# A change to a kernel

A Trainium2 kernel in raw Bass. Each change is traced through the code before it is run; then its result is given, and at the end why.

## The inputs

From the reference program:

~~~python
kernel_name = 'mk_perceiver_d2_seqx_r2_e4c3b0'
~~~

The reference program's inputs, by name, type and shape:

~~~text
x: float32 [1, 512, 512]
ctx_1024: float32 [1, 8192, 512]
mask_BxS2_bk0: bool [1, 8192]
mask_Bx1xSxS2_ik1: int32 [1, 1, 512, 8192]
L0_xattn_Wq: float32 [512, 512]
L0_xattn_bq: float32 [512]
L0_xattn_Wkv: float32 [1024, 512]
L0_xattn_bkv: float32 [1024]
L0_xattn_qn_w: float32 [32]
L0_xattn_qn_b: float32 [32]
L0_xattn_kn_w: float32 [32]
L0_xattn_kn_b: float32 [32]
L0_xattn_Wo: float32 [512, 512]
L0_xattn_bo: float32 [512]
L0_attn_w_qkv: float32 [512, 1536]
L0_attn_b_qkv: float32 [1536]
L0_attn_w_out: float32 [512, 512]
L0_attn_b_out: float32 [512]
L0_ffn_router: float32 [512, 8]
L0_ffn_W1: float32 [8, 512, 2048]
L0_ffn_W2: float32 [8, 2048, 512]
L1_xattn_Wq: float32 [512, 512]
L1_xattn_bq: float32 [512]
L1_xattn_Wk: float32 [512, 512]
L1_xattn_bk: float32 [512]
L1_xattn_Wv: float32 [512, 512]
L1_xattn_bv: float32 [512]
L1_xattn_Wo: float32 [512, 512]
L1_xattn_bo: float32 [512]
L1_attn_cantor_coords: float32 [1024]
L1_attn_Wq: float32 [512, 512]
L1_attn_Wk: float32 [512, 512]
L1_attn_Wv: float32 [512, 512]
L1_attn_Wo: float32 [512, 512]
L1_attn_bo: float32 [512]
L1_ffn_Wg: float32 [512, 8]
L1_ffn_W1: float32 [8, 512, 1024]
L1_ffn_W2: float32 [8, 1024, 512]
~~~

## The kernel

This version passes the check below. Parts that the changes do not touch are left out, as marked.

~~~python
from contextlib import ExitStack
import numpy as np
import concourse.bass as bass
from concourse import mybir
F32 = mybir.dt.float32
F32R = mybir.dt.float32r
BF16 = mybir.dt.bfloat16
I32 = mybir.dt.int32
U8 = mybir.dt.uint8
ALU = mybir.AluOpType
ACT = mybir.ActivationFunctionType
AX = mybir.AxisListType.X
S = 512
# ... lines 14 to 21 left out
class Queue:
    def __init__(self, sem):
        self.sem, self.n, self.items, self.seen = sem, 0, [], {}
    def wait(self, *toks):
        for tok in toks:
            if tok is None:
                continue
            if isinstance(tok, list):
                self.wait(*tok)
                continue
            sem, val = tok
            if self.seen.get(sem.num, 0) < val:
                self.seen[sem.num] = val
                self.items.append(lambda e, sem=sem, val=val: e.wait_ge(sem, val))
    def own(self):
        if self.n:
            self.wait((self.sem, self.n))
    def run(self, f):
        self.items.append(f)
    def sig(self, f):
        self.n += 1
        sem = self.sem
        self.items.append(lambda e: f(e).then_inc(sem, 1))
        return (sem, self.n)
    def dma(self, chan, out, in_):
# ... lines 47 to 49 left out
        self.items.append(lambda e: e.dma_start(out, in_).then_inc(sem, 16))
        return (sem, chan.n)
class PoolQueue(Queue):
    def sig(self, f):
        self.own()
        return Queue.sig(self, f)
def program(nc, A, upto=6):
    ctx = ExitStack()
    with ctx:
# ... lines 59 to 74 left out
        PS = ctx.enter_context(nc.psum_tensor("PS", [128, 8, 512], F32))
        def sem(name):
            return ctx.enter_context(nc.semaphore(name))
        PE, AC, DV, SP = (Queue(sem(n)) for n in ("s_pe", "s_act", "s_dve", "s_sp"))
# ... lines 79 to 91 left out
        def count_of(count_ap, count_tok):
            regs = {}
            for q in queues:
                q.wait(count_tok)
                q.own()
# ... lines 97 to 102 left out
        def repeat(regs, body):
            saved = [(q.sem, q.n, q.seen, q.items) for q in queues]
            banks, rings = list(fb), dict(ring)
# ... lines 106 to 153 left out
        X = at("X", 0, [128, 4, S])
# ... lines 155 to 160 left out
        fb = [[] for _ in range(8)]
        def dv_chain(*ops):
            for f in ops:
                DV.own()
# ... lines 165 to 167 left out
        def rsqrt(v, y, n, eps, mult=1.0, q=None, tmp=None):
# ... lines 169 to 175 left out
            for _ in range(3):
# ... lines 177 to 182 left out
                else:
                    ops.append(lambda e: e.scalar_tensor_tensor(out=y, in0=b, scalar=1.5, in1=y, op0=ALU.add, op1=ALU.mult))
            for f in ops:
                q.own()
                tok = q.sig(f)
            return tok
        BS = small("BS", [128, 4, 6])
        MV = small("MV", [128, 4, 2])
        RS = small("RS", [128, 4])
        def stats(t):
            DV.own()
            return DV.sig(lambda e: e.bn_stats(BS[:, t, :], X[:, t, :]))
        def norm_scale(tx, q):
            DV.wait(tx)
            for t in range(4):
                tb = DV.sig(lambda e, t=t: e.bn_aggr(MV[:, t, :], BS[:, t, :]))
            q.wait(tb)
            return rsqrt(MV[:, :, 1], RS[:, :], 4, 1e-5, 1.0, q, RT)
        def layernorm(XN, tr, free):
            DV.wait(tr, free)
            return [DV.sig(lambda e, t=t: e.tensor_scalar(XN[:, t, :], X[:, t, :], MV[:, t, 0:1], RS[:, t:t + 1],
                                                          ALU.subtract, ALU.mult)) for t in range(4)]
        def transposed(XN, txn, XH, XL, banks, free):
            PE.wait(t_cf)
            out = []
            for k in range(4):
# ... lines 209 to 214 left out
                th = AC.sig(lambda e, k=k: e.activation(XH[:, k, :], PS[:, banks[k], :], ACT.Copy))
# ... lines 216 to 219 left out
                out.append(tl)
            return out
        def split(src, hi, lo, tsrc, free=None, eng=None):
            AC.wait(tsrc, free)
            th = AC.sig(lambda e: e.activation(hi, src, ACT.Copy))
# ... lines 225 to 305 left out
        def centered(raw, hi, lo, banks, tok, later=False):
# ... lines 307 to 333 left out
        def out_weights(w, b, to, free, got):
# ... lines 335 to 341 left out
            def part(k):
                AC.wait(got["w"])
                th = AC.sig(lambda e: e.activation(hi[:, k, :], raw[:, k, :], ACT.Copy))
                DV.wait(th, got["w"])
                got["wo"].append(DV.sig(lambda e: e.tensor_tensor(lo[:, k, :], raw[:, k, :], hi[:, k, :].bitcast(F32), ALU.subtract)))
                if b is not None:
                    DV.wait(got["b"])
                    DV.sig(lambda e: e.tensor_tensor(X[:, k, :], X[:, k, :], BO[:], ALU.add))
            return [load] + [lambda k=k: part(k) for k in range(4)]
        def attend(first, nch, steps, goal, start, scores, turned, stat, flag, side, between=(), before=0, every=1,
# ... lines 352 to 356 left out
            st = {"n": 0, "banks": 2, "free": [list(fb[4]) + start, list(fb[5]) + start]}
            pt_free = [list(start) for _ in PT]
            pa_free = [list(start) for _ in PA]
            exps, pa_tok, mb_free, m_tok, row_tok, e_tok, out = {}, {}, [None], {}, {}, {}, {}
            acc = {"o": list(fb[6]) + start, "l": list(fb[7]) + start}
            def slot():
                if parts[0] == nch * NH and st["banks"] == 2:
                    st["free"] += [list(fb[i]) for i in range(4)]
# ... lines 365 to 369 left out
            def maxima(h):
                g, i = divmod(h, 4)
                mx = MX[:, i, 0:nmx].rearrange("p (t k) -> p t k", t=4)
                DV.own()
# ... lines 374 to 397 left out
            def max_rows(g):
# ... lines 399 to 406 left out
                tok = AC.sig(lambda e: e.activation(MROW[:], PS[0:16, bank, :], ACT.Copy))
# ... lines 408 to 424 left out
            def add_pair(G, i):
# ... lines 426 to 429 left out
                pt_free[r0].append(tok)
                pt_free[r1].append(tok)
            def products(G):
# ... lines 433 to 438 left out
                for i in range(4):
                    r = (4 * G + i) % len(PT)
                    tok = PE.sig(lambda e, i=i, r=r: e.matmul(
                        PS[32 * i:32 * i + 32, 6, q0:q1], stat(4 * g + i, jj), PT[r][:, q0 - s0:q1 - s0],
                        start=jj == 0, stop=jj == NJ - 1, tile_position=(0, 32 * i), skip_group_check=True))
# ... lines 444 to 446 left out
            def totals(G):
# ... lines 448 to 454 left out
                for i in range(4):
# ... lines 456 to 461 left out
                    tok = PE.sig(lambda e, i=i, src=src: e.matmul(
                        PS[32 * i:32 * i + 32, 7, q0:q1], ONE[:, 0:32], src[:, q0 - s0:q1 - s0],
                        start=jj == (1 if pairs else 0), stop=last, tile_position=(0, 32 * i), skip_group_check=True))
                    if pairs:
                        pa_free[a] = [tok]
                    else:
                        pt_free[r].append(tok)
                if last:
                    finish("l", g, tok)
            def finish(which, g, tok):
                bank, dst = (6, OS) if which == "o" else (7, LR)
                if first:
                    AC.wait(tok, start if g == 0 else None)
                    f = 1.0 if flag is None else flag
                    tok = AC.sig(lambda e: e.activation(dst[:, g, :], PS[:, bank, :], ACT.Copy, scale=f))
                else:
# ... lines 478 to 480 left out
                    DV.own()
# ... lines 482 to 484 left out
            def rescale(g):
                DV.wait(e_tok[g], ring.get("eb"))
                s, bank = slot()
                for i in range(4):
                    h, q = 4 * g + i, 32 * i
                    DV.wait(ring.get("eb"))
                    DV.own()
# ... lines 492 to 500 left out
                DV.own()
# ... lines 502 to 505 left out
            def normal(g, c):
                DV.wait(out["o", g], out["l", g], ring.get("rec"))
                DV.own()
                tok = dv_chain(lambda e: e.reciprocal(REC[:, c], LR[:, g, c]),
                               lambda e: e.tensor_tensor(REC[:, c], REC[:, c], OS[:, g, c], ALU.mult))
                def rest():
                    out.setdefault(g, []).append(split(REC[:, c], OTH[g][:, c], OTL[g][:, c], tok))
                return rest
            parts, heads, pend = [0], [0], []
            def do_part():
                h, c = divmod(parts[0], nch)
                scores(h, c)
                parts[0] += 1
                if c == nch - 1:
                    maxima(h)
                    if h % 4 == 3:
                        pend.append([h // 4, 2])
            def due():
                if pend:
                    pend[0][1] -= 1
                    if pend[0][1] <= 0:
                        max_rows(pend.pop(0)[0])
            between = list(between)
            for _ in range(before):
                between.pop(0)()
            k = 0
            while parts[0] < min(goal(-1), nch * NH):
                do_part()
                if between and k % every == 0:
                    between.pop(0)()
                if k % 2:
                    due()
                side(-1000 + k)
                k += 1
            for f in between:
                f()
            while pend:
                due()
            NG = 4 * NJ
            later, lag = [], 3 if pairs else 1
            for G in range(NG + lag + 1):
                want = min(goal(G), nch * NH)
                m = max(0, want - parts[0])
                cut = [(m * i + 3) // 4 for i in range(5)]
                def some(i):
                    for _ in range(cut[i], cut[i + 1]):
                        do_part()
                if G < NG:
                    one(G, 0)
                some(0)
                if G < NG:
                    one(G, 1)
                some(1)
                if 1 <= G <= NG:
                    products(G - 1)
                if G < NG:
                    one(G, 2)
                some(2)
                if G < NG:
                    one(G, 3)
                some(3)
                for f in later:
                    f()
                later = []
                if pairs and G < NG and G % 2:
                    for i in range(4):
                        add_pair(G, i)
                if pairs and G >= 3 and G % 2 == 0 and (G - 3) // 2 < NG // 2:
                    totals(G - 3)
                if not pairs and 1 <= G <= NG:
                    totals(G - 1)
                due()
                for g in range(3):
                    d = G - NJ * (g + 1) - lag
                    w = 64 if pairs else 128
                    if 0 <= d < 512 // w:
                        later.append(normal(g, slice(w * d, w * d + w)))
                side(G)
            for t in range(4):
                later.append(normal(3, slice(128 * t, 128 * t + 128)))
                if t:
                    later.pop(0)()
            later.pop(0)()
            for i, b in enumerate((4, 5, 0, 1, 2, 3)[:st["banks"]]):
                fb[b] = st["free"][i]
            fb[6], fb[7] = acc["o"], acc["l"]
            return out
# ... lines 593 to 615 stand in the diff
               at("WORC", Z + 72 * KB, [128, 4, S]))
        def cross(first, tqs, tkd, tvs, mk, tmk, tr4, start, flag, side, between=(), tiles_after=0, add=None, end=None, before=0, every=1):
            ks_free, ks_tok, kp_free, kp_tok = [None] * 3, {}, [None] * 2, {}
            def gate():
                for q in (DV, AC, PO):
                    q.wait(start)
            def load_stack(h):
                r = h % 3
                SP.wait(ks_free[r], tkd, start if h < 3 else None)
                for n, hl in enumerate((0, 1, 0)):
                    tok = SP.dma(chan(f"ks{r}"), KS[r][32 * n:32 * n + 32, :], KD[hl, 32 * h:32 * h + 32, :])
                ks_tok[h] = tok
            def load_tiles(c):
                r, g, k0 = c % 2, c // 4, 512 * (c % 4)
                SP.wait(kp_free[r], start if c < 2 else None)
                for n, hl in enumerate((0, 1, 0)):
                    SP.dma(chan(f"kp{r}"), KP[r][32 * n:32 * n + 32, :, :],
                           KD[hl, 128 * g:128 * g + 128, k0:k0 + 512].rearrange("(h d) n -> d h n", d=HD))
                kp_tok[c] = SP.dma(chan(f"kp{r}"), KP[r][96:100, :, :], R4[:, k0:k0 + 512].unsqueeze(1).broadcast_to([4, 4, 512]))
            def scores(h, c):
                n = 8 * h + c
                t, half = divmod(c, 2)
                b = 2 * (n % 2)
                PE.wait(tqs, ks_tok[h], fb[b], fb[b + 1])
                for i in range(2):
                    k0 = 1024 * half + 512 * i
                    tok = PE.sig(lambda e, i=i, k0=k0: e.matmul(
                        PS[:, b + i, :], QS[0:96, h, 128 * t:128 * t + 128], KS[h % 3][:, k0:k0 + 512],
                        start=True, stop=True))
                DV.wait(tok, tmk, ring.get(("jk", n % 2)))
                ps = PS[:, b:b + 2, :].rearrange("p a n -> p (a n)")
                ring["jk", n % 2] = dt = DV.sig(lambda e: e.tensor_tensor_reduce(
                    JK[n % 2][:], ps, mk(t, half), 1.0, -3e38, ALU.add, ALU.max, MX[:, h % 4, c:c + 1]))
                fb[b] = fb[b + 1] = [dt]
                if c == 7:
                    ks_free[h % 3] = tok
                    if end is not None:
                        end[:] = [tok, dt]
                    if h + 3 < NH:
                        load_stack(h + 3)
            def turned(h, j, bank):
                c = 4 * (h // 4) + j // 4
                r, k0 = c % 2, 128 * (j % 4)
                PE.wait(kp_tok[c])
                if add is None:
                    tok = PE.sig(lambda e: e.matmul(PS[:, bank, :], KP[r][:, h % 4, k0:k0 + 128], QS[0:100, h, :],
                                                    start=True, stop=True))
                else:
                    tok = PE.sig(lambda e: add(
                        e, e.matmul(PS[:, bank, :], KP[r][:, h % 4, k0:k0 + 128], QS[0:100, h, :],
                                    start=True, stop=not add.more), j, PS[:, bank, :]))
                if h % 4 == 3 and j % 4 == 3:
                    kp_free[r] = tok
                    if c + 2 < 16:
                        load_tiles(c + 2)
                return tok
            load_stack(0)
            if callable(tmk):
                tmk = tmk()
            load_stack(1)
            load_stack(2)
            loaded, between = [], list(between)
            if len(between) > tiles_after:
                between.insert(tiles_after, lambda: room.__setitem__(0, True))
            if before:
                between.insert(before, gate)
                before += 1
            else:
                gate()
            room = [False]
            def side2(G):
                if not loaded and (room[0] or not between or G >= 0):
                    loaded.append(0)
                    SP.wait((PE.sem, PE.n), tr4() if callable(tr4) else tr4)
                    load_tiles(0)
                    load_tiles(1)
                side(G)
            def goal(G):
                if G < 0:
                    return 38
                return 38 + 2 * (G + 1)
            return attend(first, 8, range(16), goal, start, scores, turned,
                          lambda h, j: V[:, j, h, :], flag, side2, between, before, every)
# ... lines 699 to 740 left out
        t_x = SP.dma(chan("x"), X[:], A["x"].rearrange("(t p) d -> p t d", p=128))
# ... lines 742 to 758 left out
        def head_norm(rows, lh, ll, wh, wl, tw, bias, tb, ws, bs, write, between=None):
# ... lines 760 to 763 left out
            for i in range(2):
# ... lines 765 to 776 left out
                DV.own()
                ring["sq", i] = tr = DV.sig(lambda e, i=i: e.tensor_reduce(
                    SU[:, 16 * i:16 * i + 16], SQ[:, i, :].rearrange("p (h d) -> p h d", d=HD), AX, ALU.add))
                if between:
                    between(i)
# ... lines 782 to 791 left out
            def turn():
# ... lines 793 to 805 left out
                th = AC.sig(lambda e: e.activation(KHL[:, r, 0], FUL[:], ACT.Copy))
# ... lines 807 to 811 left out
                tails.append(tail)
            scales.append(scale)
            turns.append(turn)
# ... lines 815 to 839 left out
        def context(hb, tct, C, src=CT, lo=None):
            r, q = hb % 2, C[hb]
            AC.wait(tct, ring.get(("ch", q)))
            th = AC.sig(lambda e: e.activation(CH[q][:], src[:, r], ACT.Copy))
# ... lines 844 to 847 left out
        def value_parts(hb, i, tch, twv, tbv, tvs, C, bank=None):
# ... lines 849 to 851 left out
            def part(m):
# ... lines 853 to 865 left out
                tvs.append(tv)
# ... lines 867 to 870 left out
        def key_write(hb, tkd, KHL=KHL):
            def f(r, th, tl):
# ... lines 873 to 877 left out
                tkd.append(tok)
            return f
        def project0(twk, tbk, twv, tbv, blocks, tct, tch, C, now, hooks):
            tkd, tvs, left = [], [], []
            todo = [(hb, i) for hb in range(8) for i in range(2)]
            for hb in range(8):
# ... lines 884 to 887 left out
                def between(i, hb=hb):
# ... lines 889 to 894 left out
                head_norm(tch[hb], lambda k, i: ch[:, k, 128 * i:128 * i + 128],
                          lambda k, i: cl[:, k, 128 * i:128 * i + 128],
                          lambda k: WKH[:, k, :], lambda k: WKL[:, k, :], twk, BC[:, 0, :], tbk,
                          HN[:, 2:3], HN[:, 3:4], key_write(hb, tkd), between)
# ... lines 899 to 960 left out
        for t in range(4):
            tok = stats(t)
# ... lines 963 to 989 left out
        def cross0(first, tqs, tkd, tvs, left, tr4):
# ... lines 991 to 996 left out
            todo = list(range(64)) if upto >= 4 else []
# ... lines 998 to 1062 left out
        between = []
        if upto >= 4:
# ... lines 1065 to 1067 left out
            between = [active[1], ordering[0], lambda: l1.update(ord=ordering[1]())]
        t_x = out_project(got["wo"], heads, WOC, between)
# ... lines 1070 to 1117 left out
        def project_stack(c, g, bank, dst, txt, tw, bias, tb, free):
# ... lines 1119 to 1126 left out
            DV.own()
# ... lines 1128 to 1139 left out
        def self_attend(w, bqk, bv, wo, bo, local, tx, ends):
# ... lines 1141 to 1145 left out
            txn = layernorm(XN1, norm_scale(tx, DV), ends)
# ... lines 1147 to 1169 left out
            tk = list(stack(KT, KSS, (0, 1, 0), "kst", tk, free))
            for g in range(4):
                tq = project_stack("q", g, 4 + g % 4, QTS, txt, tw["q"], bq, tb, None)
            tq = list(stack(QTS, QS, (0, 0, 1), "qst", tq, tw["q"]))
            tv = []
            for j in range(4):
# ... lines 1176 to 1187 left out
                tv.append(tok)
# ... lines 1189 to 1264 left out
        def choose(regs, x, ways):
# ... lines 1266 to 1281 left out
            own = [chan(f"x{i}") for i in range(3)]
            was = [(q.items, q.sem, q.n, q.seen) for q in qs]
            inner = []
            for _, body in ways:
                for q, c, (_, _, _, seen) in zip(qs, own, was):
                    q.items, q.sem, q.n, q.seen = [], c.sem, c.n, dict(seen)
                body()
                inner.append([(q.items, q.n) for q in qs])
            toks = []
            for i, (q, c, (items, sm, n, seen)) in enumerate(zip(qs, own, was)):
# ... lines 1292 to 1296 left out
                toks.append((c.sem, c.n))
            return toks
        def experts(layer, tx, ends, hooks, redo=None):
# ... lines 1300 to 1316 left out
            def prep1(s, q2=DV):
                r, q = s % 3, s % 2
                AC.wait(fw[1, s], w1_free[q])
                th = AC.sig(lambda e: e.activation(W1H[q][:], W1R[r][:], ACT.Copy))
                q2.wait(th, fw[1, s], w1_free[q])
                w1t[s] = q2.sig(lambda e: e.tensor_tensor(W1L[q][:], W1R[r][:], W1H[q][:].bitcast(F32), ALU.subtract))
            def prep2(s, a=2, d=1):
                r, q = s % 3, s % 2
                AC.wait(fw[2, s], w2_free[q])
                ta = AC.sig(lambda e: e.activation(W2H[q][:, 0:a, :], W2R[r][:, 0:a, :], ACT.Copy))
# ... lines 1327 to 1344 left out
            txn = layernorm(XNF, norm_scale(tx, DV), ends)
# ... lines 1346 to 1350 left out
            for k, b in enumerate(banks):
# ... lines 1352 to 1360 left out
                else:
                    fb[b] = [q.sig(lambda e, k=k, b=b: e.activation(XTF[:, k, :], PS[:, b, :], ACT.Copy))]
            PE.wait(fb[0], fb[1])
            for k in range(4):
                PE.wait(fb[banks[k]])
                tok = PE.sig(lambda e, k=k: e.matmul(PS[32 * k:32 * k + 32, 0, :], RWT[:, k, :], XTF[:, k, :], start=True,
                                                     stop=True, tile_position=(0, 32 * k), skip_group_check=True))
            AC.wait(tok)
            tok = AC.sig(lambda e: e.activation(HF[0][:], PS[:, 0, :], ACT.Copy))
# ... lines 1370 to 1414 left out
            def select(x):
                r = x % 2
                DV.wait(sel_free[r])
                DV.own()
                for t in range(4):
                    sel_t[r] = DV.sig(lambda e, t=t: e.tensor_scalar(SEL[r][:, t, :], slots, PM[:, t, x:x + 1], None, ALU.is_equal))
            def table(x):
# ... lines 1422 to 1429 left out
                DV.own()
# ... lines 1431 to 1459 left out
            def places(*which):
                ops = []
                for i in which:
# ... lines 1463 to 1474 left out
                    ops.append(lambda e, i=i: e.tensor_copy(SLI[:, :, i], SLF[:, :, i]))
                return dv_chain(*ops)
            def turn(base, tcn, hooks):
# ... lines 1478 to 1490 left out
                def tokens(x):
                    for c in range(2):
# ... lines 1493 to 1501 left out
                        th = AC.sig(lambda e, n=n, ps=ps: e.activation(XGH[n][:], ps, ACT.Copy))
# ... lines 1503 to 1524 left out
                def turned(c, s):
# ... lines 1526 to 1532 left out
                    th = AC.sig(lambda e: e.activation(HTH[c][:], ps, ACT.Copy))
# ... lines 1534 to 1554 left out
                def few_first(s):
                    x = s // nfb
                    PE.wait(fw[1, s], xgt[x, 1], fb[1])
                    for k in range(4):
                        tok = PE.sig(lambda e, k=k: e.matmul(
                            PS[32 * k:32 * k + 32, 1, :], XGF[x % 2][:, k, :], W1R[s % 3][:, k, :], start=True, stop=True,
                            tile_position=(0, 32 * k), skip_group_check=True))
                    AC.wait(tok, hf_free[1])
                    hf_t[1] = AC.sig(lambda e: e.activation(HF[1][:], PS[:, 1, :], ACT.Copy))
# ... lines 1564 to 1574 left out
                def few_second(s):
# ... lines 1576 to 1585 left out
                    for i, w in enumerate(ws):
                        for k in range(4):
                            tok = PE.sig(lambda e, i=i, k=k, w=w: e.matmul(
                                PS[32 * k:32 * k + 32, 5, :], HX[:, k, :], w[:, k, :].bitcast(F32), start=f == 0 and i == 0,
                                stop=f == nfb - 1 and i == len(ws) - 1, tile_position=(0, 32 * k), skip_group_check=True))
                    if f == nfb - 1:
                        AC.wait(tok, ys_free[1])
                        AC.sig(lambda e: e.activation(YS[1][:], PS[:, 5, :], ACT.Copy))
                def few_sum():
# ... lines 1595 to 1597 left out
                    AC.sig(lambda e: e.activation(YS[1][0:32, :], PS[0:32, 5, :], ACT.Copy))
# ... lines 1599 to 1619 left out
                for s in range(NS_ + 3):
# ... lines 1621 to 1638 left out
                    if s >= 3 and (s - 3) % nfb == nfb - 1:
                        jobs.append(((s - 3) // nfb, lambda: None, few_sum))
                    for d, many, few in ((2, lambda s: second(1, s), few_second), (1, lambda s: turned(1, s), few_turned),
                                         (0, lambda s: first(1, s), few_first)):
                        if 0 <= s - d < NS_:
                            jobs.append(((s - d) // nfb, lambda f=many, s=s - d: f(s), lambda f=few, s=s - d: f(s)))
# ... lines 1645 to 1685 left out
            def combine(tsl, tys, first=True):
# ... lines 1687 to 1697 left out
                def part(n):
                    t, i = divmod(n, 2)
                    DV.wait(toks[n])
                    DV.own()
                    yg_free[n % 4] = tok = DV.sig(lambda e, n=n, t=t, i=i: e.scalar_tensor_tensor(
                        out=X[:, t, :], in0=YG[n % 4][:], scalar=GT[:, t, i:i + 1], in1=X[:, t, :], op0=ALU.mult, op1=ALU.add))
                    if n + 4 < 8:
                        fetch(n + 4)
                    return stats(t) if i and layer == 0 and first else tok
# ... lines 1707 to 1765 left out
        def shared(tmk):
# ... lines 1767 to 1788 left out
            tr = AC.sig(lambda e: e.activation(UR[:], MK[0:1, 0, :], ACT.Copy, scale=uf))
# ... lines 1790 to 1832 left out
        def attend1(first, tqs, tkd, tvs, tmk, tr4, start, side, between, end):
# ... lines 1834 to 1843 left out
            heads = cross(first, tqs, tkd, tvs, lambda t, half: MK[:, t, 1024 * half:1024 * half + 1024], tmk, tr4,
                          start, None, side, between, 6, add, end)
# ... lines 1846 to 1891 left out
        def cross1(combines):
# ... lines 1893 to 1914 left out
            def q_project():
                for g in range(4):
# ... lines 1917 to 1923 left out
                    DV.own()
# ... lines 1925 to 1928 left out
                st["qs"] = list(stack(QT, QS, (0, 0, 1), "qs", [th, tl], tok))
# ... lines 1930 to 2001 left out
        t_out = SP.dma(chan("out"), A["out"].rearrange("(t p) d -> p t d", p=128), X[:])
# ... lines 2003 to 2043 left out
    before = np.triu(np.ones((128, 128), np.float32), 1)
# ... lines 2045 to 2080 left out
~~~

## The check

Each version is built for the chip and then run in the instruction-level simulator with its race detector on. The run must end, and the outputs must be finite and agree with the reference within bounds. A version can fail by a data race, a semaphore race, a deadlock, NaN or inf, wrong values, a read of memory that it has not written, or a refusal by the build. The simulator fills memory that was never written with NaN and refuses most reads of bytes that still belong to an earlier tile.

## Change 1, to the kernel above

~~~diff
--- before.py
+++ after.py
@@ -593,23 +593,27 @@
         def out_project(tw, heads, WO, between=()):
             hi, lo, _ = WO
             PE.wait(tw)
-            between = list(between)
+            between, added = list(between), []
             for g in range(4):
                 if g and between:
                     between.pop(0)()
                 for t in range(4):
                     PE.wait(heads[g][t] if g == 3 else heads[g][-1])
-                    if g == 0:
-                        PE.wait(fb[t])
+                    PE.wait(added[t] if g else fb[t])
                     for n, (a, b) in enumerate(((OTH, hi), (OTH, lo), (OTL, hi))):
                         tok = PE.sig(lambda e, g=g, t=t, a=a, b=b, n=n: e.matmul(
                             PS[:, t, :], a[g][:, 128 * t:128 * t + 128], b[:, g, :],
-                            start=g == 0 and n == 0, stop=g == 3 and n == 2))
+                            start=g == 0 and n == 0, stop=g in (0, 3) and n == 2, skip_group_check=g > 0))
+                    if g == 0:
+                        DV.wait(tok)
+                        DV.own()
+                        added.append(DV.sig(lambda e, t=t: e.tensor_tensor(PS[:, t, :], PS[:, t, :], X[:, t, :], ALU.add)))
                     if g == 3:
+                        AC.wait(tok)
                         DV.wait(tok)
-                        fb[t] = [DV.sig(lambda e, t=t: e.tensor_tensor(X[:, t, :], X[:, t, :], PS[:, t, :], ALU.add))]
-                        tx = stats(t)
-            return tx
+                        fb[t] = [AC.sig(lambda e, t=t: e.activation(X[:, t, :], PS[:, t, :], ACT.Copy)),
+                                 DV.sig(lambda e, t=t: e.bn_stats(BS[:, t, :], PS[:, t, :]))]
+            return [fb[t] for t in range(4)]
         KS = [at(f"KS{i}", Z + o * KB, [96, 2048], F32R) for i, o in enumerate((0, 8, 72))]
         KP = [at(f"KP{i}", Z + (56 + 8 * i) * KB, [100, 4, 512], F32R) for i in range(2)]
         WOC = (at("WOHC", Z, [128, 4, S], F32R), at("WOLC", Z + 8 * KB, [128, 4, S], F32R),
~~~

### Trace

1. The diff, in order.
   - `between, added = list(between), []`: a new list for DVE tokens.
   - The bank wait: group 0 still waits `fb[t]`; groups 1 to 3 wait `added[t]`.
   - The matmul flags on banks 0 to 3: `stop` is now also true at g=0, n=2, and `skip_group_check` is true for g>0.
   - After group 0 of each t: a DVE add `PS[:, t, :] = PS[:, t, :] + X[:, t, :]`.
   - At g=3: the DVE add into X and `stats(t)` give way to an ACT copy of PS to `X[:, t, :]` and a DVE `bn_stats` of PS to `BS[:, t, :]`.
   - The return value: a list of four token lists in place of one tuple.

2. Does the added list have an entry before it is read? For g=0, t runs 0,1,2,3 and appends four tokens. At g=1, t=0, `PE.wait(added[0])` finds the first; at g=3, t=3, `added[3]` finds the last. The conditional expression does not evaluate `added[t]` at g=0. The index is sound.

3. Can this cycle deadlock? PE issues three matmuls for t=0 and the last token goes to DVE. DVE adds and signals. PE goes on to t=1,2,3 without needing that token, then waits for it at g=1. DVE waits only on PE's group-0 token and its own earlier work. The group-3 ACT and DVE waits use PE tokens already queued. The change adds no cycle.

4. Does accumulation continue over a bank that DVE wrote? At g=0, n=0, `start=True` clears the bank's bits and sets them for the written columns: 128 partitions by 512 columns, the whole bank. n=1 and n=2 accumulate. The Trainium skill's PSUM page says VectorE writes neither set nor clear `has_written`, and a matmul without the first flag adds where the bit is set. The bits are set by group 0, so g=1, n=0 adds onto group 0 plus X. The seed warning on that page concerns clear bits, and here they are set. At the end PS holds X plus all twelve products, up to fp32 rounding.

5. Is the DVE add legal? It has one PSUM input and one SBUF input, and a fp32 PSUM output of 512 elements, 2048 bytes, one bank. GpSimd is not involved. The group is closed by `stop` at g=0, n=2 before DVE reads it. Groups 1 to 3 carry `start=False` and the skip flag, and the last one has `stop=True` at g=3, n=2. The printed flags leave no open group to object to.

6. Is the in-place DVE add ordered with PE? `DV.wait(tok)` precedes it and `PE.wait(added[t])` follows it. While DVE works on bank 0, PE may write bank 1, which is a different bank. `DV.own()` orders earlier DVE writes to X, such as the `BO` additions in `part(k)`, before the read. If a `between` hook changed X after this add, that change would be lost; the bodies of `active` and `ordering` are left out, and no printed line shows one doing so.

7. Is the ACT write of `X[:, t, :]` ordered behind DVE reads? DVE's add at g=0 signals, PE waits for it at g=1, PE's g=3 token follows, and `AC.wait(tok)` sees that token. The earlier reads by `layernorm` are behind `DV.own()` in the same chain. The write-after-read closes.

8. Is `bn_stats` ordered against BS? `stats(t)` had `DV.own()`, and the new line has none. The previous readers of BS are `bn_aggr` calls on the DVE queue. The `DV.own()` before each group-0 add waits for every DVE signal issued before it, and the four new writes go to disjoint `BS[:, t, :]`. The next `bn_aggr` follows `DV.wait(tx)`, with all four DVE tokens. The input has 512 fp32 elements per partition, the same length as before.

9. Does the nested return work? `Queue.wait` recurses on `list`, so `[[a,b],...]` unrolls to eight tuples. `norm_scale(tx, DV)` therefore makes DVE wait for ACT's four writes of X, and `layernorm` follows on the same queue. The use of `t_x` between this and the experts is in omitted lines, and nothing printed indexes it. The bank release is also complete: `fb[t]` names both readers, so the next PE writer waits for both.

10. What orders the two new readers of bank t against each other? The lines are `AC.wait(tok)`, `DV.wait(tok)`, then `AC.sig(... e.activation(X[:, t, :], PS[:, t, :], ACT.Copy))` and `DV.sig(... e.bn_stats(BS[:, t, :], PS[:, t, :]))`. For t=0 both become ready on the same PE count. Neither waits for the other's token. Both stream 512 columns of bank 0 over partitions 0 to 127, so all four quadrants coincide. The same happens for t=1 and t=3, with banks 1 and 3.

11. Is a read beside a read harmless? By bytes it is: no value is changed. The Trainium skill's PSUM section on bank collisions says otherwise for the bank: ScalarE read with VectorE read on one bank and quadrant raises `PSUM_COLLISION`, and colliding readers mostly get wrong data. The old code had DVE as the only engine reading these banks here. The printed two-engine split chains, such as `part(k)`, make DVE wait for ACT's `th`; here no such wait exists. Queue backlog could separate the two in time, but no semaphore does.

12. Weighing. Accumulation, legality, token indexing and the X ordering close on the printed lines. The one access left open is the pair of unordered reads of banks 0 to 3 by ACT and DVE at g=3. The check names a PSUM bank conflict among the data races, and this pair is met at the first `out_project`. What remains uncertain is whether the detector counts two reads. The forecast is a bank conflict there.

Verdict before the run: it fails with a data race (chance of passing: 44 in 100).

### Result

The version failed with a data race.

~~~text
PsumBankConflict: PSUM bank conflict (core 0): DVE READ(PS) and the earlier Activation READ(PS) both use PSUM bank 0, partitions 0-31, and nothing orders them: the earlier instruction is Activation instruction #420 and engine DVE is only synchronized with Activation instructions through #419.
Prior Instruction I-29410 : ACT Activation wait:S[s_pe]>=1297 out=[dt.float32@X_49_set:[[2048, 128], [1, 512]]] in=[dt.float32@PS_set:[[4096, 128], [1, 512]], 0, 1, 0] func=ActivationFunctionType.Copy  update:S[s_act]++1
Current Instruction I-38550 : DVE BNStats wait:S[s_pe]>=1297 out=[dt.float32@BS_56_set:[[24, 128], [1, 6]]] in=[dt.float32@PS_set:[[4096, 128], [1, 512]]]  update:S[s_dve]++1
~~~

## Trying a fix

Steps 10 and 11 found it: at g=3, t=0, Activation #420 (I-29410) and `BNStats` (I-38550) both wait only for `s_pe` >= 1297 and read bank 0. DVE is synchronized through #419 only. `DV.sig(... bn_stats ...)` must also wait for that copy's token.

~~~diff
--- before.py
+++ after.py
@@ -611,7 +611,7 @@
                     if g == 3:
                         AC.wait(tok)
-                        DV.wait(tok)
-                        fb[t] = [AC.sig(lambda e, t=t: e.activation(X[:, t, :], PS[:, t, :], ACT.Copy)),
-                                 DV.sig(lambda e, t=t: e.bn_stats(BS[:, t, :], PS[:, t, :]))]
+                        tc = AC.sig(lambda e, t=t: e.activation(X[:, t, :], PS[:, t, :], ACT.Copy))
+                        DV.wait(tok, tc)
+                        fb[t] = [tc, DV.sig(lambda e, t=t: e.bn_stats(BS[:, t, :], PS[:, t, :]))]
             return [fb[t] for t in range(4)]
         KS = [at(f"KS{i}", Z + o * KB, [96, 2048], F32R) for i, o in enumerate((0, 8, 72))]
~~~

For each t, `DV.wait(tok, tc)` puts the statistics behind the ACT copy, so the two reads of banks 0 to 3 are ordered. ACT does not wait for those statistics, so no cycle arises, and no space is added. DVE is then also behind every new X write. The remaining risk is a left-out user of the nested return value, or a left-out hook that touches X, which the first conflict could have hidden. A pass is likely. Chance of passing: 84 in 100.

The patched version passed the check.

The run confirms that the token order clears the conflict at g=3 and that no further fault shows in the simulator; it says nothing of a chip, where the patched version was not run. The patch cures the fault: `DV.wait(tok, tc)` puts each bank's statistics behind its copy. It gives up only the overlap of those two reads of one bank, and keeps the rest of the change. The left-out users and hooks in the forecast were named as a risk, not read.

## Why change 1 failed

The deciding rule is that accesses by two engines to one PSUM bank and quadrant must be ordered, reads against reads included; the Trainium skill's PSUM page states it. Before the change DVE alone read these banks here: its add wrote X, and `stats(t)` read X in SBUF.

A chip would be exposed too. The page measured ScalarE read with VectorE read on one bank and quadrant: error 1004 and mostly wrong data. This kernel on a chip is not run.

The trace in hindsight. The forecast was right, and steps 10 and 11 decided it. Step 12 is false where it says that the check names a PSUM bank conflict among the data races: the printed check lists a data race and does not mention a bank conflict; the result is what counts the bank conflict as one. Step 10 lists t=1 and t=3 but the loop gives t=2 too, an omission. The doubt of step 12, whether two reads count, is settled by the message. Step 6 rested on the left-out bodies of `active` and `ordering`; the patched version keeps that order of add and hooks and passes, so the simulator's outputs show no lost X update. It also keeps the DVE add into an accumulating bank, the flags and the nested return, so steps 4, 5 and 9 hold there. That the failing call is the first `out_project` is likely; the message does not name the call.

To carry over. When a change gives a finished PSUM bank a second reading engine, check that the two engines' accesses to one bank and quadrant are ordered, by one engine's wait for the other's token or by a chain of waits through another engine; a shared wait on the matmul alone leaves them unordered.
